# A change to a kernel

A Trainium2 kernel in Tile for eight cores. Each change is traced through the code before it is run; then its result is given, and at the end why.

## The reference

~~~python
import numpy as np
import jax
import jax.numpy as jnp
def _softmax(x, axis=-1):
    return jax.nn.softmax(x, axis=axis)
def _gelu(x):
    return jax.nn.gelu(x, approximate=True)
def _silu(x):
    return jax.nn.silu(x)
def _sigmoid(x):
    return jax.nn.sigmoid(x)
def _layernorm(x, axis=-1, eps=1e-05):
    m = jnp.mean(x, axis=axis, keepdims=True)
    v = jnp.var(x, axis=axis, keepdims=True)
    return (x - m) / jnp.sqrt(v + eps)
def _scatter_add(tgt, idx, src, axis=0):
    return tgt.at[idx].add(src)
def _segment_sum(src, seg, n):
    return jax.ops.segment_sum(src, seg, n)
kernel_name = 'mk_seq_preln_d1_jaxref_r4_cb5bee'
def setup_float32(seed: int=0):
    np.random.seed(seed)
    _w = jnp.asarray
    def _L0_attn_setup():
        import jax, jax.numpy as jnp
        import numpy as np
        H = 256
        F = 1024
        B, S = (4, 1024)
        EPS = 1e-05
        def _layernorm(x, scale, bias):
            mu = jnp.mean(x, axis=-1, keepdims=True)
            var = jnp.var(x, axis=-1, keepdims=True)
            return (x - mu) * jax.lax.rsqrt(var + EPS) * scale + bias
        key = jax.random.key(0)
        ks = jax.random.split(key, 4)
        x = jax.random.normal(ks[0], (B, S, H), dtype=jnp.float32)
        W_ret = jax.random.normal(ks[1], (H, H), dtype=jnp.float32) * 0.02
        b_ret = jnp.zeros((H,), dtype=jnp.float32)
        ln1_scale = jnp.ones((H,), dtype=jnp.float32)
        ln1_bias = jnp.zeros((H,), dtype=jnp.float32)
        W1 = jax.random.normal(ks[2], (H, F), dtype=jnp.float32) * 0.02
        b1 = jnp.zeros((F,), dtype=jnp.float32)
        W2 = jax.random.normal(ks[3], (F, H), dtype=jnp.float32) * 0.02
        b2 = jnp.zeros((H,), dtype=jnp.float32)
        ln2_scale = jnp.ones((H,), dtype=jnp.float32)
        ln2_bias = jnp.zeros((H,), dtype=jnp.float32)
        return {'x': x, 'W_ret': W_ret, 'b_ret': b_ret, 'ln1_scale': ln1_scale, 'ln1_bias': ln1_bias, 'W1': W1, 'b1': b1, 'W2': W2, 'b2': b2, 'ln2_scale': ln2_scale, 'ln2_bias': ln2_bias}
    _L0_attn_in = _L0_attn_setup()
    def _L0_ffn_setup():
        import jax, jax.numpy as jnp
        import numpy as np
        EPS = 1e-06
        LN_EPS = 1e-05
        def _absmean_core(W):
            gamma = jnp.mean(jnp.abs(W)) + EPS
            Ws = W / gamma
            Wq = jnp.sign(Ws) * jnp.minimum(jnp.round(jnp.abs(Ws)), 1.0)
            return (Wq, gamma)
        @jax.custom_vjp
        def absmean(W):
            return _absmean_core(W)[0]
        def _absmean_fwd(W):
            Wq, gamma = _absmean_core(W)
            return (Wq, gamma)
        def _absmean_bwd(gamma, g):
            return (g / gamma,)
        absmean.defvjp(_absmean_fwd, _absmean_bwd)
        def layernorm(x, w, b, eps=LN_EPS):
            mu = jnp.mean(x, axis=-1, keepdims=True)
            var = jnp.mean((x - mu) ** 2, axis=-1, keepdims=True)
            return (x - mu) * jax.lax.rsqrt(var + eps) * w + b
        key = jax.random.key(0)
        k1, k2, k3 = jax.random.split(key, 3)
        d, h = (256, 1024)
        B, T = (8, 512)
        return {'x': jax.random.normal(k1, (B, T, d), jnp.float32), 'W_fc': jax.random.normal(k2, (h, d), jnp.float32), 'ln_w': jnp.ones((h,), jnp.float32), 'ln_b': jnp.zeros((h,), jnp.float32), 'W_proj': jax.random.normal(k3, (d, h), jnp.float32)}
    _L0_ffn_in = _L0_ffn_setup()
    _d = {'L0_attn_x': _L0_attn_in['x'], 'L0_attn_W_ret': _L0_attn_in['W_ret'], 'L0_attn_b_ret': _L0_attn_in['b_ret'], 'L0_attn_ln1_scale': _L0_attn_in['ln1_scale'], 'L0_attn_ln1_bias': _L0_attn_in['ln1_bias'], 'L0_attn_W1': _L0_attn_in['W1'], 'L0_attn_b1': _L0_attn_in['b1'], 'L0_attn_W2': _L0_attn_in['W2'], 'L0_attn_b2': _L0_attn_in['b2'], 'L0_attn_ln2_scale': _L0_attn_in['ln2_scale'], 'L0_attn_ln2_bias': _L0_attn_in['ln2_bias'], 'L0_ffn_W_fc': _L0_ffn_in['W_fc'], 'L0_ffn_ln_w': _L0_ffn_in['ln_w'], 'L0_ffn_ln_b': _L0_ffn_in['ln_b'], 'L0_ffn_W_proj': _L0_ffn_in['W_proj']}
    _x0 = _d['L0_attn_x']
    _d['L0_attn_x'] = jax.random.normal(jax.random.fold_in(jax.random.key(0), 1), (16, 1024, 256), dtype=_x0.dtype)
    del _x0
    return _d
def reference_float32(L0_attn_x, L0_attn_W_ret, L0_attn_b_ret, L0_attn_ln1_scale, L0_attn_ln1_bias, L0_attn_W1, L0_attn_b1, L0_attn_W2, L0_attn_b2, L0_attn_ln2_scale, L0_attn_ln2_bias, L0_ffn_W_fc, L0_ffn_ln_w, L0_ffn_ln_b, L0_ffn_W_proj):
    def _L0_attn_ref(x, W_ret, b_ret, ln1_scale, ln1_bias, W1, b1, W2, b2, ln2_scale, ln2_bias):
        import jax, jax.numpy as jnp
        import numpy as np
        H = 256
        F = 1024
        B, S = (4, 1024)
        EPS = 1e-05
        def _layernorm(x, scale, bias):
            mu = jnp.mean(x, axis=-1, keepdims=True)
            var = jnp.var(x, axis=-1, keepdims=True)
            return (x - mu) * jax.lax.rsqrt(var + EPS) * scale + bias
        sig = jax.nn.sigmoid(jnp.einsum('bsh,hk->bsk', x, W_ret) + b_ret)
        def ema_step(carry, s_t):
            xi = 0.5 * s_t + 0.5 * carry
            return (xi, xi)
        _, ret = jax.lax.scan(ema_step, jnp.zeros((x.shape[0], x.shape[2]), x.dtype), jnp.transpose(sig, (1, 0, 2)))
        retention_output = jnp.transpose(ret, (1, 0, 2))
        h = _layernorm(x + retention_output, ln1_scale, ln1_bias)
        ffn = jnp.einsum('bsf,fh->bsh', jax.nn.gelu(jnp.einsum('bsh,hf->bsf', h, W1) + b1), W2) + b2
        out = _layernorm(h + ffn, ln2_scale, ln2_bias)
        return out
    def _L0_ffn_ref(x, W_fc, ln_w, ln_b, W_proj):
        import jax, jax.numpy as jnp
        import numpy as np
        EPS = 1e-06
        LN_EPS = 1e-05
        def _absmean_core(W):
            gamma = jnp.mean(jnp.abs(W)) + EPS
            Ws = W / gamma
            Wq = jnp.sign(Ws) * jnp.minimum(jnp.round(jnp.abs(Ws)), 1.0)
            return (Wq, gamma)
        @jax.custom_vjp
        def absmean(W):
            return _absmean_core(W)[0]
        def _absmean_fwd(W):
            Wq, gamma = _absmean_core(W)
            return (Wq, gamma)
        def _absmean_bwd(gamma, g):
            return (g / gamma,)
        absmean.defvjp(_absmean_fwd, _absmean_bwd)
        def layernorm(x, w, b, eps=LN_EPS):
            mu = jnp.mean(x, axis=-1, keepdims=True)
            var = jnp.mean((x - mu) ** 2, axis=-1, keepdims=True)
            return (x - mu) * jax.lax.rsqrt(var + eps) * w + b
        h = jnp.einsum('btd,hd->bth', x, absmean(W_fc))
        h = jax.nn.gelu(h, approximate=False)
        h = layernorm(h, ln_w, ln_b)
        return jnp.einsum('bth,dh->btd', h, absmean(W_proj))
    x = L0_attn_x
    x = x + _L0_attn_ref(_layernorm(x, axis=-1), L0_attn_W_ret, L0_attn_b_ret, L0_attn_ln1_scale, L0_attn_ln1_bias, L0_attn_W1, L0_attn_b1, L0_attn_W2, L0_attn_b2, L0_attn_ln2_scale, L0_attn_ln2_bias)
    x = x + _L0_ffn_ref(_layernorm(x, axis=-1), L0_ffn_W_fc, L0_ffn_ln_w, L0_ffn_ln_b, L0_ffn_W_proj)
    return x
_drawn_inputs = setup_float32
def setup_float32(seed=0):
    import zlib
    import numpy as np
    out = dict(_drawn_inputs(seed))
    spreads = {'L0_attn_b_ret': (0.0, 0.589),
     'L0_attn_ln1_scale': (1.0, 0.2),
     'L0_attn_ln1_bias': (0.0, 0.1),
     'L0_attn_b1': (0.0, 0.368),
     'L0_attn_b2': (0.0, 0.1),
     'L0_attn_ln2_scale': (1.0, 0.2),
     'L0_attn_ln2_bias': (0.0, 0.1),
     'L0_ffn_ln_w': (1.0, 0.2),
     'L0_ffn_ln_b': (0.0, 0.1)}
    factors = {}
    for name, (base, spread) in spreads.items():
        noise = np.random.default_rng([zlib.crc32(name.encode()), seed]).standard_normal(out[name].shape)
        drawn = base * np.exp(spread * noise) if base else spread * noise
        out[name] = jnp.asarray(drawn.astype(out[name].dtype))
    for name, factor in factors.items():
        out[name] = (out[name] * factor).astype(out[name].dtype)
    return out
def setup_inputs():
    return {k: jnp.asarray(v).astype(jnp.bfloat16) for k, v in setup_float32(0).items()}
def reference(**inputs):
    out = reference_float32(**{k: v.astype(jnp.float32) for k, v in inputs.items()})
    return jax.tree.map(lambda v: v.astype(jnp.bfloat16), out)
~~~

## The kernel

This version passes the check below. Parts that the changes do not touch are left out, as marked.

~~~python
from concourse import bass, mybir
from concourse.libnrt import PhysicalAddress, get_dma_mask_from_physical, logical_to_physical_core_id
BF = mybir.dt.bfloat16
F32 = mybir.dt.float32
ACT = mybir.ActivationFunctionType
ALU = mybir.AluOpType
MESH = ("core_a", "core_b", "hbm")
# ... lines 8 to 30 stand in the diff
    return {"L0_attn_x": (MESH, None, None), "L0_ffn_W_fc": (MESH, None), "L0_ffn_W_proj": (None, MESH),
            "L0_ffn_ln_w": (MESH,)}
def phys_core(arm, rank):
    lg = arm.logical - arm.logical % 8 + rank
    return logical_to_physical_core_id(lg, arm.node_id_4, trn_type="TRN2")
def route(arm):
    rank = arm.logical % 8
    dst = phys_core(arm, 0)
    mask = get_dma_mask_from_physical(phys_core(arm, rank), dst)
    return rank, PhysicalAddress.from_phys(dst), mask
class Buf:
    def __init__(self, pool, name):
        self.pool, self.name, self.h, self.ops = pool, name, None, []
# ... lines 44 to 47 left out
class Program:
    SAME = {"PE": 0, "ACT": 125, "DVE": 125, "POOL": 80, "SP": 0, "DMA": 0, "RX": 0}
    def __init__(self):
        self.ops = []
        self.last = {}
        self.pools = {}
    def pool(self, name, n):
        self.pools[name] = n
    def buf(self, pool, name):
        return Buf(pool, name)
    def op(self, name, alts, fn, reads=(), writes=(), lag=None, delay=0, mode=None, after=(), off=0):
        o = Op()
        o.name, o.alts, o.fn, o.lag, o.off, o.delay, o.mode = name, alts, fn, lag, off, delay, mode
        o.preds, o.succs, o.bufs, o.start, o.idx = set(), set(), set(), None, len(self.ops)
        norm = lambda accs: [(a, None) if isinstance(a, Buf) else a for a in accs]
        for b, part in norm(reads):
            for (bb, pp), st in self.last.items():
                if bb is b and (part is None or pp is None or part == pp):
                    o.preds.update(st[0])
        for b, part in norm(writes):
            for (bb, pp), st in self.last.items():
                if bb is b and (part is None or pp is None or part == pp):
                    o.preds.update(st[0])
                    o.preds.update(st[1])
        for b, part in norm(reads):
            self.last.setdefault((b, part), [set(), set()])[1].add(o)
            o.bufs.add(b)
        for b, part in norm(writes):
            self.last[(b, part)] = [{o}, set()]
            o.bufs.add(b)
        o.preds.update(after)
        o.preds.discard(o)
        for p in o.preds:
            p.succs.add(o)
        for b in o.bufs:
            b.ops.append(o)
        self.ops.append(o)
        return o
    def lat(self, a, b):
        return self.SAME[a] if a == b else 180
    def schedule(self):
# ... lines 89 to 105 left out
        while ready:
            cands = []
            for o in ready:
                t_slot = 0
                for b in o.new:
                    if b not in self.slot_of:
                        t = min((t for t in slots[b.pool] if t is not None), default=None)
                        if t is None:
# ... lines 114 to 124 stand in the diff
            s, _, _, o, e, dur = min((c for c in cands if c[4] == first[4] and c[0] <= limit), key=lambda c: (c[1], c[0], c[2]))
            o.start, o.eng = s, e
            table = o.mode or table
            free[e] = s + (dur * COLD if e == "PE" and s < COLD_UNTIL else dur)
            o.end = free[e] + o.delay
            for b in o.new:
                if b not in self.slot_of:
                    i = min((t, i) for i, t in enumerate(slots[b.pool]) if t is not None)[1]
                    slots[b.pool][i] = None
                    self.slot_of[b] = i
            for b in o.bufs:
                uses[b] -= 1
                if not uses[b] and b.pool is not None:
                    slots[b.pool][self.slot_of[b]] = max(x.end for x in b.ops) + 180
            order.append(o)
            ready.remove(o)
            for n in o.succs:
                left[n] -= 1
                if not left[n]:
                    arrive(n)
        assert len(order) == len(self.ops)
# ... lines 146 to 152 stand in the diff
    B = lambda pool, name: pr.buf(pool, name)
    V = lambda eng: {"DVE": K.nc.vector, "ACT": K.nc.scalar, "POOL": K.nc.gpsimd}[eng]
    MM = 0.513
    xg = [B(None, f"xg{g}") for g in range(4)]
    w = {n: B(None, n) for n in ("ra", "rb", "wret", "wl", "w1", "w2", "g2", "bl2", "va", "vb")}
    def load(name, buf, part, nbytes, fn, eng="DMA"):
        pr.op(name, {eng: max(720, nbytes / 330.0)}, lambda e, fn=fn: fn(), writes=[(buf, part)], delay=1600, lag="load",
              off=1e6 * len(pr.ops))
    for u in range(len(UNITS[0])):
        load(f"ldx0_{u}", xg[0], u, 262144 * UNITS[0][u] / 4, lambda u=u: K.load_x(0, u))
# ... lines 163 to 174 left out
    for n, rows in (("a", 8), ("b", 17)):
# ... lines 176 to 187 left out
    def rstd(nm, mv, js, scale, eps, lag):
        ve, rs = B("ve", "ve" + nm), B("rs", "rs" + nm)
        j0, j1 = js[0], js[-1] + 1
        pr.op("ve" + nm, VE_ALT, lambda e: V(e).tensor_scalar(
            ve[:, j0:j1], mv[:, j0:j1, 1], eps, scale, op0=ALU.add, op1=ALU.mult), reads=[(mv, j) for j in js], writes=[ve], lag=lag)
        pr.op("rs" + nm, {"POOL": 345 + 160 * len(js)}, lambda e: K.nc.gpsimd.tensor_tensor(
            rs[:, j0:j1], ve[:, j0:j1], K.mhalf[:, j0:j1], op=ALU.pow), reads=[ve], writes=[rs], lag=lag)
        return rs
    def normalize(nm, dst, src, parts, wparts, js, mv, rs, lag, cost=256):
        for j in js:
# ... lines 198 to 204 stand in the diff
            pr.op("ng" + nm, {"DVE": 71}, lambda e: K.nc.vector.scalar_tensor_tensor(
                ng[:, j0:j1], mv[:, j0:j1, 0], -1.0, rs[:, j0:j1], op0=ALU.mult, op1=ALU.mult),
                reads=[*((mv, j) for j in js), rs], writes=[ng], lag=lag)
        def fn(e, j):
            if e == "ACT":
                K.nc.scalar.activation(dst(j), src(j), ACT.Identity, bias=ng[:, j:j + 1], scale=rs[:, j:j + 1])
# ... lines 211 to 222 stand in the diff
        for ui, nj in enumerate(UNITS[g]):
            nm = f"A{g}_{ui}"
            js = list(range(nj))
            N = 128 * nj
            xj = lambda j, g=g, j0=j0: K.xg[g][:, j0 + j, :]
            mv = B("mv", "mv" + nm)
# ... lines 229 to 235 stand in the diff
                    reads=[w["bl2"]], writes=[(xg[g], ui)], lag=lb, off=6000)
            ups = B("tr", "ups" + nm)
            for j in range(nj):
                def t_u(e, u=u, ups=ups, nj=nj, j=j):
                    pv = ups[:, 0:256 * nj].rearrange("p (k j q) -> p k j q", k=2, j=nj)
                    for k in range(2):
# ... lines 242 to 285 stand in the diff
                    pv = nps[:, 0:256 * nj].rearrange("p (k j q) -> p k j q", k=2, j=nj)
                    for k in range(2):
                        K.nc.tensor.transpose(pv[:, k, j, :], zn[:, j, k * P:(k + 1) * P], K.ident[:])
                pr.op(f"tn{nm}_{j}", {"PE": 140}, t_n, reads=[(zn, j)], writes=[(nps, j)], lag=lc)
            def h_of(e, g=g, nps=nps, nj=nj, N=N, j0=j0):
                for k in range(2):
                    K.nc.scalar.activation(hT[g][:, k, j0 * P:j0 * P + N], nps[:, k * N:(k + 1) * N], ACT.Identity,
                                           bias=K.hbias[:, k:k + 1], scale=K.vcol("L0_attn_ln1_scale", k))
            pr.op("h" + nm, {"ACT": 2 * (237 + .833 * N)}, h_of, reads=[nps, w["va"]], writes=[(hT[g], ui)], lag=lc)
            j0 += nj
    vT, x1 = {}, [B(None, f"x1_{g}") for g in range(4)]
    b1p = B(None, "b1p")
    def b1_fold():
        bp = B("tok", "b1ps")
        def fn(e):
            for m in range(8):
                for k in range(2):
                    K.nc.tensor.matmul(bp[:, m:m + 1], K.w1[:, k, m * P:(m + 1) * P], K.b2v[:, k:k + 1],
                                       start=(k == 0), stop=(k == 1))
# ... lines 305 to 307 left out
    def stage_b(g):
        la, lb, lc = (f"B{g}{i}" for i in "abc")
        aT = B("aT", f"aT{g}")
        for m in range(8):
            ap = B("mm", f"ap{g}_{m}")
            def mm(e, ap=ap, m=m):
                for k in range(2):
                    K.nc.tensor.matmul(ap[:], K.w1[:, k, m * P:(m + 1) * P], hT[g][:, k, :], start=(k == 0), stop=(k == 1))
# ... lines 316 to 319 left out
        vT[g] = B("vT", f"vT{g}")
        mv, mv2 = B("mv", f"mvo{g}"), B("mv", f"mvx{g}")
        xj = lambda j: K.x1[g][:, j, :]
        for i in range(2):
            js = [2 * i, 2 * i + 1]
            sl = slice(2 * i, 2 * i + 2)
            fps = {}
            for j in js:
                fp = fps[j] = B("tok", f"fp{g}_{j}")
                def mm(e, fp=fp, j=j):
                    for m in range(8):
                        K.nc.tensor.matmul(fp[:, 0:256], aT[:, m, j * P:(j + 1) * P], K.w2[:, m, :], start=(m == 0), stop=(m == 7))
                        if m == 0:
                            for k in range(2):
                                K.nc.tensor.matmul(fp[:, k * P:(k + 1) * P], hT[g][:, k, j * P:(j + 1) * P], K.ident[:],
                                                   start=False, stop=False, skip_group_check=True)
                pr.op(f"fp{g}_{j}", {"PE": 8 * 256 * MM + 140}, mm, reads=[aT, w["w2"], hT[g]], writes=[fp], lag=lb)
                stats(f"o{g}", lambda j, fp=fp: fp[:, 0:256], lambda j, fp=fp: [fp], [j], mv, lb)
                if O_EVAC:
                    pr.op(f"oev{g}_{j}", {"ACT": 264}, lambda e, fp=fp, j=j: K.nc.scalar.copy(o[:, j, :], fp[:, 0:256]),
                          reads=[fp], writes=[(o, j)], lag=lb)
            rs = rstd(f"o{g}_{i}", mv, js, 1.0, EPS, lb)
            if O_EVAC:
                normalize(f"o{g}", lambda j: o[:, j, :], lambda j: o[:, j, :], lambda j: [(o, j)], lambda j: [(o, j)], js, mv, rs, lb)
# ... lines 344 to 352 stand in the diff
            rs2 = rstd(f"x{g}_{i}", mv2, js, 1.0, EPS, lc)
            normalize(f"v{g}", lambda j: v[:, j, :], xj, lambda j: [(x1[g], j)], lambda j: [(v, j)], js, mv2, rs2, lc)
            vps = B("tr", f"vps{g}_{i}")
            for j in js:
                def t_v(e, j=j, vps=vps):
                    pv = vps[:, 0:512].rearrange("p (k j q) -> p k j q", k=2, j=2)
                    for k in range(2):
                        K.nc.tensor.transpose(pv[:, k, j % 2, :], v[:, j, k * P:(k + 1) * P], K.ident[:])
                pr.op(f"tv{g}_{j}", {"PE": 140}, t_v, reads=[(v, j)], writes=[(vps, j)], lag=lc)
# ... lines 362 to 364 left out
            pr.op(f"xc{g}_{i}", {"POOL": 1107}, lambda e, sl=sl: K.nc.gpsimd.tensor_tensor(
                K.x1[g][:, sl, :], K.x1[g][:, sl, :], K.bcj("crow", 2), op=ALU.add),
                reads=[crow], writes=[(x1[g], j) for j in js], lag=lc, off=8000)
    G, wpc, crow = B(None, "G"), B(None, "wpc"), B(None, "crow")
    def prep():
        la, lb, lc = "P0", "P1", "P2"
# ... lines 371 to 387 left out
            pr.op(f"gt{i}", {"DVE": 192}, lambda e, i=i: nv().tensor_scalar(
                K.gt[:, i], K.wl[:, i], K.thr[:, i:i + 1], None, op0=ALU.is_gt), reads=[thr, w["wl"]], writes=[(gt, i)], lag=lb)
            pr.op(f"lt{i}", {"DVE": 192}, lambda e, i=i: nv().tensor_scalar(
                K.lt[:, i], K.wl[:, i], K.thr[:, 2 + i:3 + i], None, op0=ALU.is_lt), reads=[thr, w["wl"]], writes=[(lt, i)], lag=lb)
# ... lines 392 to 406 left out
        cp, kp, cb = B("tok", "cp"), B("tok", "kp"), B(None, "cb")
# ... lines 408 to 416 left out
        pr.op("kp", {"PE": 1100}, f_kp, reads=[G, lnbb], writes=[kp], lag=lc)
        pr.op("crow", {"ACT": 264}, lambda e: K.nc.scalar.copy(K.crow[:], kp[:, 0:256]), reads=[kp], writes=[crow], lag=lc)
        for hh in range(2):
            pr.op(f"wpc{hh}", {"POOL": 2050}, lambda e, hh=hh: K.nc.gpsimd.tensor_tensor(
                K.wpc[:, hh * 4:hh * 4 + 4, 0:256], K.G[:, hh * 4:hh * 4 + 4, 512:768],
                K.cb[:].unsqueeze(1).to_broadcast([P, 4, 256]), op=ALU.subtract), reads=[G, cb], writes=[(wpc, hh)], lag=lc)
    def square(e, dst, src):
        if e == "ACT":
            K.nc.scalar.activation(dst, src, ACT.Square)
# ... lines 426 to 432 stand in the diff
            def mm(e, pp=pp, m=m):
                for k in range(2):
                    K.nc.tensor.matmul(pp[:], K.G[:, m, k * P:(k + 1) * P], vT[g][:, k, :], start=(k == 0), stop=(k == 1))
            pr.op(f"pp{g}_{m}", {"PE": 1024 * MM}, mm, reads=[vT[g], G], writes=[pp], lag=la)
            pr.op(f"erf{g}_{m}", {"ACT": 478}, lambda e, pp=pp, m=m: K.nc.scalar.activation(pT[:, m, :], pp[:], ACT.Gelu),
                  reads=[pp], writes=[(pT, m)], lag=la, mode="erf")
            pr.op(f"sq{g}_{m}", SQ_ALT, lambda e, m=m: square(e, p2[:, m, :], pT[:, m, :]),
                  reads=[(pT, m)], writes=[(p2, m)], lag=la)
        j0 = 0
        for pi, nj in enumerate(PIECES[g]):
            for j in range(j0, j0 + nj):
                yp = B("tok", f"yp{g}_{j}")
                def mm(e, yp=yp, j=j):
                    for m in range(8):
                        K.nc.tensor.matmul(yp[:, 0:257], pT[:, m, j * P:(j + 1) * P], K.wpc[:, m, :], start=(m == 0), stop=(m == 7))
                    for m in range(8):
                        K.nc.tensor.matmul(yp[:, 257:258], p2[:, m, j * P:(j + 1) * P], K.onec[:], start=False,
# ... lines 450 to 476 stand in the diff
    stage_a(1)
    stage_a(2)
    stage_a(3)
    prep()
    for g in range(4):
        stage_b(g)
# ... lines 483 to 486 left out
def kernel(tc, ins, outs):
    nc = tc.nc
    out, x = outs[0], ins["L0_attn_x"]
    pr = Program()
    K = Kernel()
    K.nc = nc
    build(pr, K)
    order = pr.schedule()
    with (
# ... lines 496 to 502 stand in the diff
        for pn, n in pr.pools.items():
            for i in range(n):
                if pn in BANKS:
                    t = ps.tile([P, 1024] if pn == "tr" else [P, 512], BF if pn == "tr" else F32, name=f"{pn}{i}")
                else:
                    t = const.tile(shapes[pn], F32 if pn in ("st", "mv", "ve", "rs", "sm") else BF, name=f"{pn}{i}")
                handles[pn, i] = t
        for b, i in pr.slot_of.items():
            b.h = handles[b.pool, i]
        def C(name, shape, dt=BF):
            t = const.tile(shape, dt, name=name)
            setattr(K, name, t)
            return t
        K.xg = [const.tile([P, 4, 256], BF, name=f"xg{g}") for g in range(4)]
        K.x1 = [const.tile([P, 4, 256], BF, name=f"x1_{g}") for g in range(4)]
        K.rows = {"a": const.tile([8, P], BF, name="rows_a"), "b": const.tile([17, P], BF, name="rows_b")}
        C("wret", [P, 2, 256]); C("w1", [P, 2, 1024]); C("w2", [P, 8, 256])
# ... lines 520 to 526 stand in the diff
        every = const.tile([P, 7, 4, 1024], BF, name="every")
        base = {}
        for g in range(4):
            s0 = (g % 2) * 512
            for ui, nj in enumerate(UNITS[g]):
                base[g, ui] = (g // 2, s0, nj, sum(UNITS[g][:ui]))
                s0 += 128 * nj
# ... lines 534 to 540 stand in the diff
            r0 = 0
            for nm, cnt in {"ra": (("L0_attn_b_ret", 2), ("L0_attn_ln1_scale", 2), ("L0_attn_ln1_bias", 2), ("L0_attn_b2", 2)),
                            "rb": (("L0_attn_b1", 8), ("L0_ffn_ln_b", 8), ("L0_ffn_ln_w", 1))}[n]:
                vec_at[nm] = r0 + (8 if n == "rb" else 0)
                (nc.gpsimd if n == "ra" else nc.sync).dma_start(out=K.rows[n[1]][r0:r0 + cnt, :], in_=ins[nm].rearrange("(k p) -> k p", p=P))
                r0 += cnt
        K.load_rows = load_rows
        def load_w(n):
            for src, dst in {
# ... lines 550 to 556 left out
        K.load_w = load_w
# ... lines 558 to 560 left out
        K.load_bc = load_bc
        K.bcj = lambda n, nj: bc[n][:].unsqueeze(1).to_broadcast([P, nj, 256])
        K.vcol = lambda nm, k: K.vecs[:, vec_at[nm] + k:vec_at[nm] + k + 1]
        K.vecs_of = lambda nm, k, n: K.vecs[:, vec_at[nm] + k:vec_at[nm] + k + n]
        K.vecs8 = lambda nm: K.vecs_of(nm, 0, 8)
# ... lines 566 to 573 left out
        K.finish_vecs = finish_vecs
        n_out = sum(len(u) for u in PIECES)
        with tc.collective(replica_groups=[list(range(8))], shared_outs=[K.asum[:], K.G[:], every[:]], sems=n_out + 2) as cc:
            def bcast(i, dst, src):
                inc = cc.remote_dma_broadcast_einops(dst, src, remote_sem=cc.sems[n_out + i], repeat="R p f -> S p R f")
                cc.wait_inc(cc.sems[n_out + i], inc, acquire=[dst])
            K.bcast = bcast
            sent = []
            def deliver(g, j0, nj):
                b, s0, nu, ju = next(base[g, u] for u in reversed(range(len(UNITS[g]))) if base[g, u][3] <= j0)
                sem = cc.sems[len(sent)]
# ... lines 585 to 592 stand in the diff
                        total = sum(bin(get_dma_mask_from_physical(phys_core(arm, i), phys_core(arm, 0))).count("1")
# ... lines 594 to 610 stand in the diff
            nc.gpsimd.memset(K.wpc[:, :, 256:257], 1.0)
            nc.gpsimd.iota(K.dith[:], pattern=[[0, 1]], base=0, channel_multiplier=1, allow_small_or_imprecise_dtypes=True)
            nc.vector.tensor_scalar(K.dith[:], K.dith[:], 63.5, -2.0 ** -14, op0=ALU.subtract, op1=ALU.mult)
            nc.scalar.activation(K.sums[:, 0:1], K.mhalf[:, 0:1], ACT.Gelu_apprx_tanh)
            with tc.manual_schedule():
                for o in order:
                    o.fn(o.eng)
~~~

## The check

Each version is built for the chip and then run in the instruction-level simulator with its race detector on. The run must end, and the outputs must be finite and agree with the reference within bounds. A version can fail by a data race, a semaphore race, a deadlock, NaN or inf, wrong values, a read of memory that it has not written, or a refusal by the build. The simulator fills memory that was never written with NaN and refuses most reads of bytes that still belong to an earlier tile. Tile gives a tile its slot at its first write; tiles of one tag take their slots in the order in which the code first writes them, while other ready work may be reordered; a deadlock over slots is found when the kernel is built.

## Change 1, to the kernel above

~~~diff
--- before.py
+++ after.py
@@ -8,23 +8,26 @@
 EPS = 1e-5
 P = 128
 UNITS = ((2, 2), (4,), (4,), (2, 2))
+MIX = (0,)
+NORM_ACT = (0,)
 PIECES = ((2, 2), (2, 2), (2, 2), (2, 1, 1))
 LAG = {
-    "A0a": -1527433, "A0b": -2113255, "A0c": -2754145, "A1a": -1491078, "A1b": -955402, "A1c": -2022999,
-    "A2a": -547648, "A2b": 873734, "A2c": 2118073, "A3a": 668968, "A3b": 2530887, "A3c": 2485281,
-    "B0a": -770164, "B0b": -3030281, "B0c": -2542400, "B1a": -1164965, "B1b": 2136750, "B1c": -2292074,
-    "B2a": 505131, "B2b": 2619250, "B2c": -473305, "B3a": -1819061, "B3b": -1011111, "B3c": -1045350,
-    "C0a": -1708931, "C0b": -470346, "C1a": 161551, "C1b": 1047874, "C2a": 2378986, "C2b": 1990825,
-    "C3a": -105145, "C3b": -3080575, "P0": 2339348, "P1": -1413082, "P2": -1172863, "load": -100000000,
-    "W": 348258,
+    "A0a": -66331, "A0b": -81677, "A0c": -45564, "A1a": -26408, "A1b": 68467, "A1c": -24943,
+    "A2a": 38447, "A2b": -27570, "A2c": -39717, "A3a": 88371, "A3b": -38699, "A3c": -32752,
+    "B0a": -89780, "B0b": 80804, "B0c": -90000, "B1a": -59445, "B1b": -39446, "B1c": 61170,
+    "B2a": 81990, "B2b": -23689, "B2c": -84718, "B3a": -87397, "B3b": -64727, "B3c": 9449,
+    "C0a": -90000, "C0b": 23694, "C0c": -3341, "C1a": -80949, "C1b": -87095, "C1c": 67205,
+    "C2a": -60177, "C2b": -90000, "C2c": -90000, "C3a": -19009, "C3b": -87329, "C3c": -90000,
+    "P0": -68801, "P1": -53864, "P2": -19511, "load": -100000000, "W": 57327,
 }
 TABLE_LOAD = 1283
-LOOKAHEAD = 60
+LOOKAHEAD = 0
 COLD_UNTIL, COLD = 16000, 1.62
 WARM = 14
-NORM_ALT = {"ACT": 450, "DVE": 319}
+NORM_ALT = True
 SQ_ALT = {"DVE": 335, "POOL": 1107, "ACT": 520}
 O_EVAC = False
+TT_ALT = {"DVE": 335, "POOL": 1107}
 VE_ALT = {"DVE": 71, "POOL": 152}
 BANKS = {"mm": 3, "tok": 3, "tr": 2}
 def input_shard_spec():
@@ -114,11 +117,14 @@
                             break
                         t_slot = max(t_slot, t)
                 else:
+                    best = None
                     for t, e, dur in o.at:
                         s = max(t, t_slot, free[e])
                         if o.mode and o.mode != table:
                             s += TABLE_LOAD
-                        cands.append((s, o.prio, o.idx, o, e, dur))
+                        if best is None or s + dur < best[0] + best[5]:
+                            best = (s, o.prio, o.idx, o, e, dur)
+                    cands.append(best)
             assert cands, "no operation can start: " + ", ".join(o.name for o in ready[:20])
             first = min(cands)
             limit = first[0] + LOOKAHEAD
@@ -146,7 +152,7 @@
         order.sort(key=lambda o: (o.start, o.idx))
         return order
 def build(pr, K):
-    pools = {"u": 2, "uT": 2, "tT": 3, "wT": 4, "zT": 2, "zn": 2, "hT": 3, "aT": 3, "p2": 2, "o": 2, "v": 2, "vT": 4,
+    pools = {"u": 2, "uT": 2, "tT": 3, "wT": 4, "zT": 2, "tk": 3, "zn": 2, "hT": 3, "aT": 3, "p2": 2, "o": 2, "v": 2, "vT": 4,
              "st": 12, "mv": 12, "ve": 16, "rs": 12, "sm": 8, **BANKS}
     for n, c in pools.items():
         pr.pool(n, c)
@@ -198,7 +204,7 @@
             pr.op(f"n{nm}_{j}", {"DVE": cost}, lambda e, j=j: K.nc.vector.tensor_scalar(
                 dst(j), src(j), mv[:, j, 0:1], rs[:, j:j + 1], op0=ALU.subtract, op1=ALU.mult),
                 reads=[*parts(j), (mv, j), rs], writes=wparts(j), lag=lag)
-    def normalize2(nm, dst, src, parts, wparts, js, mv, rs, lag, dve=319):
+    def normalize2(nm, dst, src, parts, wparts, js, mv, rs, lag, dve=319, act=450):
         ng = B("ve", "ng" + nm)
         j0, j1 = js[0], js[-1] + 1
         if NORM_ALT:
@@ -211,12 +217,82 @@
             else:
                 K.nc.vector.tensor_scalar(dst(j), src(j), mv[:, j, 0:1], rs[:, j:j + 1], op0=ALU.subtract, op1=ALU.mult)
         for j in js:
-            pr.op(f"n{nm}_{j}", {e: dve if e == "DVE" else c for e, c in NORM_ALT.items()} or {"DVE": dve}, lambda e, j=j: fn(e, j),
+            pr.op(f"n{nm}_{j}", {"ACT": act, "DVE": dve} if NORM_ALT else {"DVE": dve}, lambda e, j=j: fn(e, j),
                   reads=[*parts(j), (mv, j), rs] + ([ng] if NORM_ALT else []), writes=wparts(j), lag=lag)
     hT = {}
     prev_w = None
+    def recur(g, nm, nj, lb, uT, ui):
+        nonlocal prev_w
+        N = 128 * nj
+        zT, wT = B("zT", "zT" + nm), B("wT", "wT" + nm)
+        fresh = g % 2 == 0 and ui == 0
+        pw, pn = (None, 0) if fresh else prev_w
+        for n in range(2):
+            rp, tT = B("mm", f"rp{nm}_{n}"), B("tT", f"tT{nm}_{n}")
+            def mm(e, rp=rp, uT=uT, n=n, N=N):
+                for k in range(2):
+                    K.nc.tensor.matmul(rp[:, 0:N], K.wret[:, k, n * P:(n + 1) * P], uT[:, k, 0:N],
+                                       start=(k == 0), stop=(k == 1))
+            pr.op(f"rp{nm}_{n}", {"PE": 2 * N * MM}, mm, reads=[uT, w["wret"]], writes=[rp], lag=lb)
+            pr.op(f"tanh{nm}_{n}", {"ACT": 144 + .833 * N}, lambda e, rp=rp, tT=tT, n=n, N=N: K.nc.scalar.activation(
+                tT[:, 0:N], rp[:, 0:N], ACT.Tanh, bias=K.hbret[:, n:n + 1], scale=0.125),
+                reads=[rp, w["va"]], writes=[tT], lag=lb, mode="tanh")
+            def scan(e, tT=tT, wT=wT, n=n, N=N, pw=pw, pn=pn):
+                init = -2.0 if pw is None else K.carry[:, n:n + 1] if pn is None else pw[:, n, pn - 1:pn]
+                K.nc.vector.tensor_tensor_scan(wT[:, n, 0:N], K.half[:, 0:N], tT[:, 0:N], init, op0=ALU.mult, op1=ALU.add)
+            pr.op(f"scan{nm}_{n}", {"DVE": 66 + 2.08 * N + (0 if fresh else 60)}, scan,
+                  reads=[tT] + ([] if fresh else [pw] if pn is None else [(pw, n)]), writes=[(wT, n)], lag=lb)
+        prev_w = (wT, N)
+        pr.op("z" + nm, {"DVE": 66 + N / .96, "POOL": 70 + 3.91 * N}, lambda e, zT=zT, uT=uT, wT=wT, N=N: V(e).tensor_tensor(
+            zT[:, :, 0:N], uT[:, :, 0:N], wT[:, :, 0:N], op=ALU.add), reads=[uT, (wT, 0), (wT, 1)], writes=[zT], lag=lb)
+        zps = B("tr", "zps" + nm)
+        def t_z(e, zT=zT, zps=zps, nj=nj, N=N):
+            zv = zT[:, :, 0:N].rearrange("d k (p j) -> d k j p", j=nj)
+            pv = zps[:, 0:256 * nj].rearrange("p (j d) -> p j d", j=nj)
+            for j in range(nj):
+                for k in range(2):
+                    K.nc.tensor.transpose(pv[:, j, k * P:(k + 1) * P], zv[:, k, j, :], K.ident[:])
+        pr.op("tz" + nm, {"PE": 2 * nj * 70}, t_z, reads=[zT], writes=[zps], lag=lb)
+        zj = lambda j, zps=zps: zps[:, j * 256:(j + 1) * 256]
+        return zps, zj
+    prev_t = None
+    carry = B(None, "carry")
+    def mix(g, nm, nj, lb, u, uT, ui):
+        nonlocal prev_w, prev_t
+        rp, th, zp = B("mm", "rp" + nm), B("tk", "th" + nm), B("tok", "zp" + nm)
+        def mm(e):
+            for j in range(nj):
+                for k in range(2):
+                    K.nc.tensor.matmul(rp[:, j * 256:(j + 1) * 256], uT[:, k, j * P:(j + 1) * P], K.wret[:, k, :],
+                                       start=(k == 0), stop=False, skip_group_check=True)
+                for k in range(2):
+                    K.nc.tensor.matmul(rp[:, j * 256 + k * P:j * 256 + (k + 1) * P], K.sel[:, k, :], K.rows["a"][:, :],
+                                       start=False, stop=(k == 1), skip_group_check=True)
+        pr.op("rp" + nm, {"PE": nj * 768 * MM}, mm, reads=[uT, w["wret"], w["ra"]], writes=[rp], lag=lb)
+        pr.op("tanh" + nm, {"ACT": 51 + .833 * 256 * nj}, lambda e: K.nc.scalar.activation(
+            th[:, 0:256 * nj], rp[:, 0:256 * nj], ACT.Tanh, scale=0.125), reads=[rp], writes=[th], lag=lb, mode="tanh")
+        before = None if g % 2 == 0 and ui == 0 else prev_t
+        def mz(e):
+            for j in range(nj):
+                d = zp[:, j * 256:(j + 1) * 256]
+                last = K.minus[:] if j == 0 and before is None else before[0][:, before[1] * 256 - 256:before[1] * 256] if j == 0 \
+                    else th[:, (j - 1) * 256:j * 256]
+                K.nc.tensor.matmul(d, K.ident[:], u[:, j, :], start=True, stop=False)
+                K.nc.tensor.matmul(d, K.decay[:, P:2 * P], last, start=False, stop=False)
+                K.nc.tensor.matmul(d, K.decay[:, 0:P], th[:, j * 256:(j + 1) * 256], start=False, stop=True)
+        pr.op("tz" + nm, {"PE": nj * 768 * MM}, mz, reads=[u, th] + ([before[0]] if before else []), writes=[zp], lag=lb)
+        prev_t = (th, nj)
+        if g % 2 == 0 and ui == len(UNITS[g]) - 1 and g + 1 not in MIX:
+            cp = B("tok", "cw" + nm)
+            def mc(e):
+                for n in range(2):
+                    K.nc.tensor.matmul(cp[:, n:n + 1], th[:, (nj - 1) * 256 + n * P:(nj - 1) * 256 + (n + 1) * P],
+                                       K.decay[:, P - 1:P], start=True, stop=True)
+            pr.op("cw" + nm, {"PE": 70}, mc, reads=[th], writes=[cp], lag=lb)
+            pr.op("cv" + nm, {"DVE": 70}, lambda e: K.nc.vector.tensor_copy(K.carry[:, 0:2], cp[:, 0:2]), reads=[cp], writes=[carry], lag=lb)
+            prev_w = (carry, None)
+        return zp, lambda j: zp[:, j * 256:(j + 1) * 256]
     def stage_a(g):
-        nonlocal prev_w
         la, lb, lc = (f"A{g}{i}" for i in "abc")
         hT[g] = B("hT", f"hT{g}")
         j0 = 0
@@ -229,7 +305,9 @@
             stats(nm, xj, lambda j, g=g, ui=ui: [(xg[g], ui)], js, mv, la)
             rs = rstd(nm, mv, js, 1.0 / 16, EPS, la)
             u = B("u", "u" + nm)
-            normalize(nm, lambda j, u=u: u[:, j, :], xj, lambda j, g=g, ui=ui: [(xg[g], ui)], lambda j, u=u: [(u, j)], js, mv, rs, la)
+            (normalize2 if g in NORM_ACT else normalize)(
+                nm, lambda j, u=u: u[:, j, :], xj, lambda j, g=g, ui=ui: [(xg[g], ui)], lambda j, u=u: [(u, j)], js, mv, rs, la,
+                **({"dve": 256, "act": 492} if g in NORM_ACT else {}))
             for i in range(0, nj, 2):
                 pr.op(f"xb{nm}_{i}", {"POOL": 1107}, lambda e, g=g, a=j0 + i: K.nc.gpsimd.tensor_tensor(
                     K.xg[g][:, a:a + 2, :], K.xg[g][:, a:a + 2, :], K.bcj("bl2", 2), op=ALU.add),
@@ -242,44 +320,19 @@
                         K.nc.tensor.transpose(pv[:, k, j, :], u[:, j, k * P:(k + 1) * P], K.ident[:])
                 pr.op(f"tu{nm}_{j}", {"PE": 140}, t_u, reads=[(u, j)], writes=[(ups, j)], lag=la)
             uT = B("uT", "uT" + nm)
-            pr.op("uT" + nm, {"ACT": 51 + 213 * nj}, lambda e, uT=uT, ups=ups, nj=nj: K.nc.scalar.copy(
-                uT[:, :, 0:128 * nj].rearrange("d k (p j) -> d k j p", j=nj),
+            pr.op("uT" + nm, {"ACT": 51 + 213 * nj}, lambda e, uT=uT, ups=ups, nj=nj, g=g: K.nc.scalar.copy(
+                uT[:, :, 0:128 * nj].rearrange("d k (j p) -> d k j p" if g in MIX else "d k (p j) -> d k j p", j=nj),
                 ups[:, 0:256 * nj].rearrange("p (k j q) -> p k j q", k=2, j=nj)), reads=[ups], writes=[uT], lag=la)
-            zT, wT = B("zT", "zT" + nm), B("wT", "wT" + nm)
-            for n in range(2):
-                rp, tT = B("mm", f"rp{nm}_{n}"), B("tT", f"tT{nm}_{n}")
-                def mm(e, rp=rp, uT=uT, n=n, N=N):
-                    for k in range(2):
-                        K.nc.tensor.matmul(rp[:, 0:N], K.wret[:, k, n * P:(n + 1) * P], uT[:, k, 0:N],
-                                           start=(k == 0), stop=(k == 1))
-                pr.op(f"rp{nm}_{n}", {"PE": 2 * N * MM}, mm, reads=[uT, w["wret"]], writes=[rp], lag=lb)
-                pr.op(f"tanh{nm}_{n}", {"ACT": 144 + .833 * N}, lambda e, rp=rp, tT=tT, n=n, N=N: K.nc.scalar.activation(
-                    tT[:, 0:N], rp[:, 0:N], ACT.Tanh, bias=K.hbret[:, n:n + 1], scale=0.125),
-                    reads=[rp, w["va"]], writes=[tT], lag=lb, mode="tanh")
-                fresh = g % 2 == 0 and ui == 0
-                pw, pn = (None, 0) if fresh else prev_w
-                def scan(e, tT=tT, wT=wT, n=n, N=N, pw=pw, pn=pn):
-                    init = -2.0 if pw is None else pw[:, n, pn - 1:pn]
-                    K.nc.vector.tensor_tensor_scan(wT[:, n, 0:N], K.half[:, 0:N], tT[:, 0:N], init, op0=ALU.mult, op1=ALU.add)
-                pr.op(f"scan{nm}_{n}", {"DVE": 66 + 2.08 * N + (0 if fresh else 60)}, scan,
-                      reads=[tT] + ([] if fresh else [(pw, n)]), writes=[(wT, n)], lag=lb)
-            prev_w = (wT, N)
-            pr.op("z" + nm, {"DVE": 66 + N / .96}, lambda e, zT=zT, uT=uT, wT=wT, N=N: K.nc.vector.tensor_tensor(
-                zT[:, :, 0:N], uT[:, :, 0:N], wT[:, :, 0:N], op=ALU.add), reads=[uT, (wT, 0), (wT, 1)], writes=[zT], lag=lb)
-            zps = B("tr", "zps" + nm)
-            def t_z(e, zT=zT, zps=zps, nj=nj, N=N):
-                zv = zT[:, :, 0:N].rearrange("d k (p j) -> d k j p", j=nj)
-                pv = zps[:, 0:256 * nj].rearrange("p (j d) -> p j d", j=nj)
-                for j in range(nj):
-                    for k in range(2):
-                        K.nc.tensor.transpose(pv[:, j, k * P:(k + 1) * P], zv[:, k, j, :], K.ident[:])
-            pr.op("tz" + nm, {"PE": 2 * nj * 70}, t_z, reads=[zT], writes=[zps], lag=lb)
-            zj = lambda j, zps=zps: zps[:, j * 256:(j + 1) * 256]
+            if g in MIX:
+                zps, zj = mix(g, nm, nj, lb, u, uT, ui)
+            else:
+                zps, zj = recur(g, nm, nj, lb, uT, ui)
             mv = B("mv", "mvz" + nm)
             stats("z" + nm, zj, lambda j, zps=zps: [zps], js, mv, lc)
             rs = rstd("z" + nm, mv, js, 1.0, 16 * EPS, lc)
             zn = B("zn", "zn" + nm)
-            normalize2("z" + nm, lambda j, zn=zn: zn[:, j, :], zj, lambda j, zps=zps: [zps], lambda j, zn=zn: [(zn, j)], js, mv, rs, lc)
+            normalize2("z" + nm, lambda j, zn=zn: zn[:, j, :], zj, lambda j, zps=zps: [zps], lambda j, zn=zn: [(zn, j)], js, mv, rs, lc,
+                       dve=452 if g in MIX else 319)
             nps = B("tr", "nps" + nm)
             for j in range(nj):
                 def t_n(e, zn=zn, nps=nps, nj=nj, j=j):
@@ -344,9 +397,9 @@
             else:
                 normalize2(f"o{g}_{i}", lambda j: o[:, j, :], lambda j, fps=fps: fps[j][:, 0:256], lambda j, fps=fps: [fps[j]],
                            lambda j: [(o, j)], js, mv, rs, lb, dve=452)
-            pr.op(f"g2_{g}_{i}", {"DVE": 335}, lambda e, sl=sl: K.nc.vector.tensor_tensor(
+            pr.op(f"g2_{g}_{i}", TT_ALT, lambda e, sl=sl: V(e).tensor_tensor(
                 o[:, sl, :], o[:, sl, :], K.bcj("g2", 2), op=ALU.mult), reads=[w["g2"]], writes=[(o, j) for j in js], lag=lb)
-            pr.op(f"x1_{g}_{i}", {"DVE": 335}, lambda e, sl=sl: K.nc.vector.tensor_tensor(
+            pr.op(f"x1_{g}_{i}", TT_ALT, lambda e, sl=sl: V(e).tensor_tensor(
                 K.x1[g][:, sl, :], o[:, sl, :], K.xg[g][:, sl, :], op=ALU.add),
                 reads=[(o, j) for j in js] + [xg[g]], writes=[(x1[g], j) for j in js], lag=lb)
             stats(f"x{g}", xj, lambda j: [(x1[g], j)], js, mv2, lc)
@@ -426,7 +479,7 @@
         else:
             V(e).tensor_tensor(dst, src, src, op=ALU.mult)
     def stage_c(g):
-        la, lb = (f"C{g}{i}" for i in "ab")
+        la, lb, lc = (f"C{g}{i}" for i in "abc")
         pT, p2 = B("aT", f"pT{g}"), B("p2", f"p2{g}")
         for m in range(8):
             pp = B("mm", f"pp{g}_{m}")
@@ -450,27 +503,27 @@
                                            stop=(m == 7), skip_group_check=True)
                 pr.op(f"yp{g}_{j}", {"PE": 8 * 257 * MM + 280}, mm, reads=[pT, p2, wpc, crow], writes=[yp], lag=lb)
                 sm, rs = B("sm", f"sm{g}_{j}"), B("rs", f"rsy{g}_{j}")
-                pr.op(f"sma{g}_{j}", {"DVE": 75}, lambda e, sm=sm, yp=yp: K.nc.vector.tensor_scalar(
-                    sm[:, 0:2], yp[:, 256:258], 1.0 / 1024, None, op0=ALU.mult), reads=[yp], writes=[sm], lag=lb)
-                pr.op(f"smb{g}_{j}", {"DVE": 69}, lambda e, sm=sm: K.nc.vector.tensor_tensor(
-                    sm[:, 2:3], sm[:, 0:1], sm[:, 0:1], op=ALU.mult), writes=[sm], lag=lb)
-                pr.op(f"smc{g}_{j}", {"DVE": 70}, lambda e, sm=sm: K.nc.vector.scalar_tensor_tensor(
-                    sm[:, 3:4], sm[:, 1:2], EPS, sm[:, 2:3], op0=ALU.add, op1=ALU.subtract), writes=[sm], lag=lb)
+                pr.op(f"sma{g}_{j}", {"DVE": 70}, lambda e, sm=sm, yp=yp: K.nc.vector.tensor_scalar(
+                    sm[:, 0:1], yp[:, 257:258], 1.0 / 1024, EPS, op0=ALU.mult, op1=ALU.add), reads=[yp], writes=[(sm, 0)], lag=lc)
+                pr.op(f"smb{g}_{j}", {"DVE": 70}, lambda e, sm=sm, yp=yp: K.nc.vector.tensor_scalar(
+                    sm[:, 1:2], yp[:, 256:257], yp[:, 256:257], -2.0 ** -20, op0=ALU.mult, op1=ALU.mult), reads=[yp], writes=[(sm, 1)], lag=lc)
+                pr.op(f"smd{g}_{j}", {"DVE": 70}, lambda e, sm=sm: K.nc.vector.tensor_tensor(
+                    sm[:, 3:4], sm[:, 0:1], sm[:, 1:2], op=ALU.add), reads=[(sm, 0), (sm, 1)], writes=[(sm, 3)], lag=lc)
                 pr.op(f"rsy{g}_{j}", {"POOL": 505}, lambda e, sm=sm, rs=rs: K.nc.gpsimd.tensor_tensor(
-                    rs[:, 0:1], sm[:, 3:4], K.mhalf[:, 0:1], op=ALU.pow), reads=[sm], writes=[rs], lag=lb)
+                    rs[:, 0:1], sm[:, 3:4], K.mhalf[:, 0:1], op=ALU.pow), reads=[sm], writes=[rs], lag=lc)
                 pr.op(f"y{g}_{j}", {"DVE": 396}, lambda e, yp=yp, rs=rs, j=j: K.nc.vector.scalar_tensor_tensor(
                     K.x1[g][:, j, :], yp[:, 0:256], rs[:, 0:1], K.x1[g][:, j, :], op0=ALU.mult, op1=ALU.add),
-                    reads=[yp, rs], writes=[(x1[g], j)], lag=lb)
+                    reads=[yp, rs], writes=[(x1[g], j)], lag=lc)
             sent, landed = B(None, f"sent{g}_{pi}"), B(None, f"landed{g}_{pi}")
             pr.op(f"out{g}_{pi}", {"POOL": 700}, lambda e, j0=j0, nj=nj: K.deliver(g, j0, nj),
-                  reads=[(x1[g], j) for j in range(j0, j0 + nj)], writes=[sent], lag=lb, delay=400)
-            pr.op(f"rx{g}_{pi}", {"RX": 1325 * nj}, lambda e: None, reads=[sent], writes=[landed], lag=lb)
-            pr.op(f"store{g}_{pi}", {"DMA": 1456 * nj}, lambda e: None, reads=[landed], lag=lb, delay=2500)
+                  reads=[(x1[g], j) for j in range(j0, j0 + nj)], writes=[sent], lag=lc, delay=400)
+            pr.op(f"rx{g}_{pi}", {"RX": 1325 * nj}, lambda e: None, reads=[sent], writes=[landed], lag=lc)
+            pr.op(f"store{g}_{pi}", {"DMA": 1456 * nj}, lambda e: None, reads=[landed], lag=lc, delay=2500)
             j0 += nj
     stage_a(0)
     junk = B("tok", "junk")
     for i in range(WARM):
-        behind = [o for o in pr.ops if o.name.startswith("scanA0_1_" if i < WARM // 2 else "stzA0_1_")]
+        behind = [o for o in pr.ops if o.name.startswith("tanhA0_1" if i < WARM // 2 else "stzA0_1_")]
         pr.op(f"warm{i}", {"PE": 263}, lambda e: K.nc.tensor.matmul(
             junk[:, 0:512], K.half[:, 0:P], K.half[:, 0:512], start=True, stop=True), writes=[(junk, i)], lag="W", after=behind)
     b1_fold()
@@ -496,7 +549,7 @@
         tc.tile_pool(name="const", bufs=1) as const,
         tc.tile_pool(name="ps", bufs=1, space=bass.MemoryType.PSUM) as ps,
     ):
-        shapes = {"u": [P, 4, 256], "uT": [P, 2, 512], "tT": [P, 512], "wT": [P, 2, 512], "zT": [P, 2, 512], "zn": [P, 4, 256],
+        shapes = {"u": [P, 4, 256], "uT": [P, 2, 512], "tT": [P, 512], "wT": [P, 2, 512], "zT": [P, 2, 512], "tk": [P, 512], "zn": [P, 4, 256],
                   "hT": [P, 2, 512], "aT": [P, 8, 512], "p2": [P, 8, 512], "o": [P, 4, 256], "v": [P, 4, 256],
                   "vT": [P, 2, 512], "st": [P, 6], "mv": [P, 4, 2], "ve": [P, 4], "rs": [P, 4], "sm": [P, 4]}
         handles = {}
@@ -520,7 +573,8 @@
         bc = {n: C(n, [P, 256]) for n in ("g2", "bl2", "crow")}
         C("G", [P, 8, 768]); C("wl", [P, 2, 256]); C("gt", [P, 2, 256]); C("lt", [P, 2, 256]); C("mine", [P, 768])
         C("lsum", [P, 2], F32); C("asum", [P, 8, 2], F32); C("wpc", [P, 8, 257])
-        C("ident", [P, P]); C("half", [P, 512]); C("mhalf", [P, 4], F32); C("ones32", [P, P], F32)
+        C("identz", [P, 2 * P]); C("decay", [P, 2 * P]); C("minus", [P, 2 * P]); C("sel", [8, 2, P]); C("carry", [P, 2], F32); C("half", [P, 512]); C("mhalf", [P, 4], F32); C("ones32", [P, P], F32)
+        K.ident = K.identz[:, 0:P]
         C("avg", [P, P]); C("onec", [P, 1]); C("dith", [P, 1], F32); C("vecs", [P, 32], F32)
         C("hbret", [P, 2], F32); C("hbias", [P, 2], F32); C("b2v", [P, 2]); C("b1p", [P, 8], F32)
         C("sums", [P, 2], F32); C("thr", [P, 4], F32); C("cb", [P, 256], F32); C("lnbb", [P, 8, P])
@@ -534,7 +588,7 @@
         def load_x(g, ui):
             b, s0, nj, j0 = base[g, ui]
             nc.sync.dma_start(out=K.xg[g][:, j0:j0 + nj, :],
-                              in_=x[b, s0:s0 + 128 * nj, :].rearrange("(p j) d -> p j d", p=P))
+                              in_=x[b, s0:s0 + 128 * nj, :].rearrange("(j p) d -> p j d" if g in MIX else "(p j) d -> p j d", p=P))
         K.load_x = load_x
         vec_at = {}
         def load_rows(n):
@@ -585,8 +639,11 @@
                 sent.append(g)
                 y = K.x1[g][:, j0:j0 + nj, :].rearrange("p j d -> p (j d)")
                 land = every[:, :, g, j0 * 256:(j0 + nj) * 256]
-                og = out.rearrange("(r b) s d -> r b s d", b=2)[:, b, s0:s0 + 128 * nu, :].rearrange(
-                    "r (p j) d -> r p j d", p=P)[:, :, j0 - ju:j0 - ju + nj, :].rearrange("r p j d -> r p (j d)")
+                og = out.rearrange("(r b) s d -> r b s d", b=2)[:, b]
+                if g in MIX:
+                    og = og[:, s0 + 128 * (j0 - ju):s0 + 128 * (j0 - ju + nj), :].rearrange("r (j p) d -> r p j d", p=P)
+                else:
+                    og = og[:, s0:s0 + 128 * nu, :].rearrange("r (p j) d -> r p j d", p=P)[:, :, j0 - ju:j0 - ju + nj, :]
                 for arm in tc.SwitchCoreId([mybir.EngineType.Pool, mybir.EngineType.SP], n=256):
                     rank, dst, mask = route(arm)
                     if rank == 0:
@@ -594,17 +651,25 @@
                                     for i in range(1, 8))
                         cc.wait_entry_barrier(synchronizes=[land])
                         cc.wait_inc(sem, total, acquire=[land])
-                        nc.sync.dma_start(out=og[0], in_=y)
-                        nc.sync.dma_start(out=og[1:8].rearrange("r p f -> p r f"), in_=land)
+                        nc.sync.dma_start(out=og[0], in_=K.x1[g][:, j0:j0 + nj, :])
+                        if g in MIX:
+                            for j in range(nj):
+                                nc.sync.dma_start(out=og[1:8, :, j, :].rearrange("r p d -> p r d"), in_=land[:, :, j * 256:(j + 1) * 256])
+                        else:
+                            nc.sync.dma_start(out=og[1:8].rearrange("r p j d -> p r (j d)"), in_=land)
                     else:
                         cc.remote_dma(land[:, rank - 1], y, remote_sem=sem, pid=dst.pnc,
                                       routing_id=dst.rid, dma_engine_mask=mask)
             K.deliver = deliver
-            nc.gpsimd.memset(K.ident[:], 1.0)
-            nc.gpsimd.affine_select(out=K.ident[:], in_=K.ident[:], pattern=[[-1, P]], compare_op=ALU.is_equal,
+            nc.gpsimd.memset(K.identz[:], 1.0)
+            nc.gpsimd.affine_select(out=K.identz[:], in_=K.identz[:], pattern=[[-1, 2 * P]], compare_op=ALU.is_equal,
                                     fill=0.0, base=0, channel_multiplier=1)
             nc.vector.memset(K.half[:], 0.5)
             nc.vector.memset(K.mhalf[:], -0.5)
+            nc.vector.memset(K.minus[:], -1.0)
+            nc.vector.tensor_tensor_scan(K.decay[:], K.half[:, 0:2 * P], K.identz[:], 0.0, op0=ALU.mult, op1=ALU.add)
+            for k in range(2):
+                nc.vector.tensor_scalar(K.sel[:, k, :], K.identz[0:8, k:k + 1].to_broadcast([8, P]), 4.0, None, op0=ALU.mult)
             nc.vector.memset(K.ones32[:], 1.0)
             nc.vector.memset(K.avg[:], 1.0 / 1024)
             nc.vector.memset(K.onec[:], 1.0)
~~~

### Trace

1. The hunks, in order.
- Constants: `MIX`, `NORM_ACT`, new `LAG`, `LOOKAHEAD = 0`, `NORM_ALT = True`, `TT_ALT`.
- `schedule`: one candidate per operation, the alternative that ends first.
- Pool `tk` of 3, [P, 512] BF.
- `normalize2`: a parameter `act`.
- `recur`: the old scan path, now with a `carry` start. `mix`: new, using banks `mm` and `tok`.
- `stage_a`: picks a path by group and picks the layout of `uT`.
- `TT_ALT` on g2 and x1; `z` may run on POOL.
- `stage_c`: variance from three small operations, and lag `lc`.
- Warm-up: waits on `tanhA0_1`.
- Tiles `identz`, `decay`, `minus`, `sel`, `carry`; `K.ident` becomes a view.
- `load_x` and `deliver`: row order of group 0. Setup instructions for the new constants.

2. Scheduler. `best` is reset in the `else` of the slot loop, and the tuple `(s, prio, idx, o, e, dur)` keeps its shape, so `c[4]` is still the engine. With `LOOKAHEAD = 0`, `first` itself satisfies `c[0] <= limit`, so `min` is never empty. The lags C0c to C3c are all in `LAG`. `NORM_ALT` as a bool is only tested for truth in the printed code. These parts hold.

3. Space. Pools: 4096+4096+3072+8192+4096+3072(tk)+4096+6144+24576+16384+4096+4096+8192 = 94208. Sixty small tiles padded to 32 B add 1920: 96128. xg and x1 16384, rows 512, wret 1024, w1 4096, w2 4096, bc 1536, G 12288: 136064. wl/gt/lt 3072, mine 1536, lsum/asum 96, wpc 4128: 144896. identz, decay, minus and sel at 512 each plus carry 32: 146976. half 1024, mhalf 32, ones32 512, avg/onec/dith/vecs 448: 148992. hbret, hbias, b2v and b1p 128, sums/thr 64, cb 1024, lnbb 2048: 152256. every 57344: 209600. The Trainium skill gives about 208 KiB usable, so about 3,200 bytes remain. PSUM stays at 3+3+2 = 8 banks.

4. Constants. `affine_select` with `pattern=[[-1, 2 * P]]` and multiplier 1 keeps 1.0 where p - i = 0, over 256 columns; columns 0..127 are the identity, so the view `K.ident` is unchanged in value. The scan gives decay[p, i] = 0.5^(i-p) for i >= p, else 0. `K.half` is filled just before it and 2P = 256 fits its 512 columns. Values below the bf16 range vanish harmlessly. `sel[:, k, :]` takes `identz[0:8, k:k+1]` times 4: row k is 4, the others 0. All are written before `manual_schedule`.

5. Is the bias product right and defined? `K.rows["a"]` has 8 rows, filled by four DMAs of 2 rows, with b_ret in rows 0 and 1. So sel.T @ rows is 4·b_ret chunk k in every token row. `rstd(..., 1.0 / 16, ...)` makes u four times the normalized input, so rp = 4(xW + b), and scale 0.125 gives half of that, as sigmoid = 0.5 + 0.5 tanh needs. The load of `w["ra"]` stands in left-out lines, but the tile itself is filled by the printed `load_rows`.

6. Accumulation bits in `rp`. Trip j=0: k=0 starts on columns 0:256, k=1 adds, then two bias matmuls add on 0:128 and 128:256. Trip j=1: `start` clears the bits of the whole bank. Does that lose j=0? Its sums are complete by then and `first_mm` clears bits, not data; PE writes land in issue order. j=1 then overwrites 256:512 and adds to bits it set itself. Columns 0:128 of each half never get a stop; the skill says `last_mm` has no observable effect, and `skip_group_check=True` is given. No sum is lost.

7. `mz`. For each j a group of three matmuls into d, start on the first and stop on the third, closed before j=1 clears the bits. decay[:, 0:P] as lhsT gives w_i = sum of 0.5^(i-p) t_p. decay[:, P:2P] on the previous tile gives 0.5^(128+i-p). Older tiles weigh under 2^-128. For the first tile `minus` = -1 yields -(0.5^(i+1) + ...) = about -0.5^i, which equals the old initial value -2.0 halved i+1 times. The constant left over is removed by the layernorm. A0_0 uses `minus` and then th columns 0:256; A0_1 uses `before[1] * 256 - 256` = 256 to 512 of A0_0's th, its last tile. th lives in a pool of 3 and two are used, and mz of A0_1 is listed as a reader, so the slot is held.

8. Layout. `load_x` for g=0 puts token s0+128j+p at [p, j], and `uT` is stored (j p), so slice j is 128 consecutive tokens. Unit 0 is tokens 0..255, unit 1 is 256..511. nps and hT keep slices per j, as do x1 and the later stages. `stage_a` passes `u` itself to `mix`, and `u` is in the read list.

9. Carry. `cw` runs at g=0, ui=1 (1 = len-1, and group 1 is not in MIX). It multiplies the last th tile, 128 features at a time, by decay[:, 127:128] = 0.5^(127-p): w at token 511 per feature. It is copied to fp32 `carry`. Group 1's `recur` has fresh False, `pn is None`, init `K.carry[:, n:n+1]`, and reads `carry`. `stage_a(0)` runs before `stage_a(1)`, so `prev_w` is set. Groups 2 and 3 follow the old path: fresh at g=2, then column 511.

10. Slots. Could `junk` hold a `tok` bank for ever? It starts after tanhA0_1 and ends after stzA0_1, which needs zpA0_1 in `tok`. The other two banks could hold zpA0_0 and another buffer; a pair fp0_* needs all of hT[0] and so cannot precede A0_1. A zn/tr knot between zps and nps is conceivable; the schedule cannot be run by hand, and the left-out lines do not settle it. u now stays until `mz`, which needs only rp, th and zp, all released forward.

11. Engines. `smb` has one PSUM tensor and a PSUM pointer scalar; the skill says pointer scalars do not count toward the one-PSUM-input limit. -2^-20·S² plus Q/1024 + EPS is variance plus EPS. POOL in TT_ALT and `z` touches SBUF only. ACT and DVE readers of one zp bank are dependent accesses that Tile orders by bank. `stats` and `normalize2` read fp32 PSUM, as they do with fp.

12. Delivery. g=0: `og` is [r, p, j, d] with tokens s0+128(j0-ju) onward. Piece 0 is j0=0; piece 1 is j0=2, ju=2, s0=256. The sender's y is (j d), so land[:, :, j*256:...] matches `og[1:8, :, j, :]` as [128, 7, 256]. Other groups: (j d) is contiguous in DRAM, so the merge holds. The DMAs stay behind the same `wait_inc` with acquire; semaphore counts are unchanged.

13. Weighing. No certain fault appears. The riskiest new access is rp's shared bank with a start per half, closed by the order of the `for j` loop in `mm`. The remaining doubts are a slot knot in the greedy schedule and the roughly 3,200 bytes of margin. The forecast is a pass.

Verdict before the run: it passes the check (chance of passing: 86 in 100).

### Result

The version passed the check.

## Why change 1 passed

A near version gave wrong values:

~~~text
AssertionError: relative error 2.396608e-02 > 2e-2
assert 0.023966081370117385 < 0.02
~~~

From that version to this one:

~~~diff
--- before.py
+++ after.py
@@ -321,6 +321,6 @@
                 pr.op(f"tu{nm}_{j}", {"PE": 140}, t_u, reads=[(u, j)], writes=[(ups, j)], lag=la)
             uT = B("uT", "uT" + nm)
-            pr.op("uT" + nm, {"ACT": 51 + 213 * nj}, lambda e, uT=uT, ups=ups, nj=nj: K.nc.scalar.copy(
-                uT[:, :, 0:128 * nj].rearrange("d k (p j) -> d k j p", j=nj),
+            pr.op("uT" + nm, {"ACT": 51 + 213 * nj}, lambda e, uT=uT, ups=ups, nj=nj, g=g: K.nc.scalar.copy(
+                uT[:, :, 0:128 * nj].rearrange("d k (j p) -> d k j p" if g in MIX else "d k (p j) -> d k j p", j=nj),
                 ups[:, 0:256 * nj].rearrange("p (k j q) -> p k j q", k=2, j=nj)), reads=[ups], writes=[uT], lag=la)
             if g in MIX:
~~~

The change could most easily have broken where group 0's transposed input is stored. `mix` takes the gate for tile j from `uT[:, k, j * P:(j + 1) * P]`, but adds the input from `u[:, j, :]`. The two must name the same tokens in the same rows.

`"d k (j p) -> d k j p" if g in MIX` keeps them equal: token p of tile j goes to column 128j + p, which matches the group 0 row order in `load_x`.

In the near version the store stayed `"d k (p j) -> d k j p"`, so with nj = 2 it went to column 2p + j. Row i of gate tile 0 then held token 128·(i % 2) + i // 2: row 0 is right, row 1 holds token 128. The decay sum ran over those permuted gates and was added to the unpermuted u.

Every value stays finite and every byte is written, so only the comparison can see it: `0.023966081370117385 < 0.02` fails. The misplaced gates belong to one group of four, plus the carry into group 1; the small excess is likely due to that (not run apart).

The rule comes from the code: a layout written by one instruction must be the one its reader slices. The two differing lines pin the cause.

On a chip. No chip run of this version is shown, and a pass in the simulator leaves that open.

The trace in hindsight. The forecast was right. Step 8 decided it: "`uT` is stored (j p), so slice j is 128 consecutive tokens" is the property that the near version lacks; step 12 follows the same order to the output.

Step 9 is false in part: "fresh at g=2, then column 511". `UNITS` gives group 3 two units, so A3_0 reads column 511 of A2_0's `wT`, but A3_1 follows N = 256 and reads column 255. Step 12 says too much in "The DMAs stay behind the same `wait_inc` with acquire": the call only announces a count, and of these DMAs only the ones that read `land` wait for it, so the store of `og[0]`, which reads `K.x1`, does not.

The space sum recounts to 209600 bytes, about 3,200 below the limit of about 212,800. The pass settles the doubt over a slot knot and over that margin for the build. Step 10 rested on left-out lines and on a guess at which buffers share the `tok` banks; step 5 left the `w["ra"]` load to left-out lines.

To carry over. When a change reorders tokens for one group, check that every producer and every slice of that group's tiles, including the transposed copy, uses the same row order, by working out the token at row 1 of the first tile.
